# A change to a kernel

A Trainium2 kernel in raw Bass. Each change is traced through the code before it is run; then its result is given, and at the end why.

## The inputs

From the reference program:

~~~python
kernel_name = 'mk_gnn_resnorm_d2_gnn_r8_558a12'
~~~

The reference program's inputs, by name, type and shape:

~~~text
x: float32 [6250, 64]
src: int32 [200000]
dst: int32 [200000]
edge_type_50: int32 [200000]
L0_gnn_relation_emb: float32 [50, 64]
L0_gnn_fc_w: float32 [64, 128]
L0_gnn_fc_b: float32 [64]
L1_gnn_initial_weight: float32 [64, 64]
L1_gnn_w_ih: float32 [12288, 4096]
L1_gnn_w_hh: float32 [12288, 4096]
L1_gnn_b_ih: float32 [12288]
L1_gnn_b_hh: float32 [12288]
~~~

## The kernel

This version passes the check below. Parts that the changes do not touch are left out, as marked.

~~~python
from contextlib import ExitStack
import concourse.bass as bass
from concourse import mybir
ALU = mybir.AluOpType
ACT = mybir.ActivationFunctionType
AX = mybir.AxisListType.X
F32 = mybir.dt.float32
BF16 = mybir.dt.bfloat16
I32 = mybir.dt.int32
P = 128
NODES = 125
BIG = float(2.0 ** 100)
NO_SCORE = -float(2.0 ** 97)
# ... lines 14 to 19 left out
def loop(eng, lo, hi, step=1):
    return eng.bass.Fori(lo, hi, step, engines=(eng.engine,), hint_back_edge=True)
# ... lines 22 to 25 left out
def wait_pool(pool, tick, sem, value):
# ... lines 27 to 29 left out
    pool.sem_inc(tick, 1)
class Chain:
    def __init__(self, eng, sem, tick=None):
        self.eng, self.sem, self.tick, self.base, self.n = eng, sem, tick, 0, 0
    def __call__(self, ins):
        self.n += 1
        ins.then_inc(self.sem, 1)
        self.eng.wait_ge(self.sem, self.base + self.n)
    def mark(self, ins):
        self.n += 1
        ins.then_inc(self.sem, 1)
    def sync(self):
        self.eng.wait_ge(self.sem, self.base + self.n)
    def loop(self, hi, step, per, body):
        assert hi % step == 0
        before = self.base + self.n
        with loop(self.eng, 0, hi - step + 1, step) as i0:
            self.base, self.n = i0 * per + before, 0
            body(i0, step)
            self.eng.sem_inc(self.tick, 1)
            assert self.n == per * step, (self.n, per)
        self.base, self.n = before + hi * per, 0
BLOCK_BACK = 4
def blocks_from(eng, table, i0, n, top):
    _, v = eng.bass.values_load_multi_w_load_instructions(
        table[0:1, ds(i0 + BLOCK_LEAD - BLOCK_BACK, n + BLOCK_BACK)], engines=(eng.engine,), min_val=0, max_val=top,
        skip_runtime_bounds_check_because="the table is held below the number of blocks")
# ... lines 57 to 60 left out
def pipelined(eng, n, body, table=None, top=0, link=None):
    def steps(i0, count, flags):
        v = blocks_from(eng, table, i0, UNROLL if count == UNROLL else 0, top) if table is not None else None
        for u in range(count):
            body(i0 + u, u, flags(u), (lambda d, u=u: v[BLOCK_BACK + u - d]))
    steps(0, UNROLL, lambda u: (True, u >= 1, u >= 2, u >= 3))
    before = link.base + link.n if link else 0
    with loop(eng, UNROLL, n - UNROLL + 1, UNROLL) as i0:
# ... lines 69 to 73 left out
        link.base, link.n = (n - UNROLL) * PER_GROUP + before, 0
    steps(n, LAG, lambda u: (False, u < 1, u < 2, True))
PER_GROUP = 8
def gnn_kernel(nc, x, src, dst, typ, relT, fc_w, fc_b, w_ih, w_hh, h_col, h_mat, b_ih, b_hh, out):
    N, C = x.shape
    E = src.shape[0]
    R = relT.shape[1]
    NB = N // NODES
    assert NB * NODES == N and NODES <= P and NB % 10 == 0 and NB <= 64
    PS = 125
    ES = E // PS
    CUTS = [0, ES * 2 // 25, ES * 6 // 25, ES * 11 // 25, ES * 18 // 25, ES]
    HIDDEN = ES * 22 // 25
    assert PS * ES == E and all(c % 32 == 0 for c in CUTS + [HIDDEN])
# ... lines 88 to 95 left out
    W = 128
# ... lines 97 to 104 left out
    AB = 2 * NB + 2
    with ExitStack() as ctx:
# ... lines 107 to 111 left out
        tab_d = [nc.dram_tensor(f"tab{h}_d", (N, W), F32).ap() for h in range(2)]
        y_d = nc.dram_tensor("y_d", (N, C), F32).ap()
        gate_d = nc.dram_tensor("gate_d", (2 * RC, 512), F32).ap()
        iota_f = sb("iota_f", [P, 512])
# ... lines 116 to 118 left out
        x0 = sb("x0", [P, NB, C])
# ... lines 120 to 126 left out
        dis = sb("dis", [P, NB])
# ... lines 128 to 130 left out
        rec = rec_e[0:PS, 0:ES, :]
        row = sb("row", [PS, ES], I32)
        stage_row = sb("stage_row", [PS, 2, 16], I32)
        stage_rec = sb("stage_rec", [PS, 2, 16, 4], I32)
# ... lines 135 to 149 left out
        with ExitStack() as ph:
            def sb1(name, shape, dt=F32):
                return ph.enter_context(nc.sbuf_tensor(name, shape, dt))
            def ps1(name, shape, dt=F32):
                return ph.enter_context(nc.psum_tensor(name, shape, dt))
            def sem1(name):
                return ph.enter_context(nc.semaphore(name))
            iota_i = sb1("iota_i", [P, 512], I32)
            part_i = sb1("part_i", [P, 1], I32)
            part_f = sb1("part_f", [P, 1])
            tri = sb1("tri", [P, P])
            ones = sb1("ones", [P, P])
            idx_i = sb1("idx_i", [PS, 3, ES], I32)
            blk_b = sb1("blk_b", [PS, ES], BF16)
            one_b = sb1("one_b", [PS, ES], BF16)
            mask_b = sb1("mask_b", [PS, ES], BF16)
            mask_2 = sb1("mask_2", [PS, 2, max(b - a for a, b in zip(CUTS, CUTS[1:]))], BF16)
            cum = sb1("cum", [PS, 2, mask_2.shape[2]])
# ... lines 168 to 173 stand in the diff
            n_groups = sb1("n_groups", [P, NB])
            end_group = sb1("end_group", [P, NB])
            gb = sb1("gb", [P, NG])
            blank = sb1("blank", [P, 32, 4], I32)
            grp_dst = sb1("grp_dst", [GP, 4, GE], I32)
            grp_src = sb1("grp_src", [GP, 4, GE], I32)
            grp_f = sb1("grp_f", [GP, 4, GE])
            grp_hi = sb1("grp_hi", [GP, 4, GE])
            lowest = sb1("lowest", [GP, 4])
            highest = sb1("highest", [GP, 4])
            span = sb1("span", [GP, 1])
            dst_t = sb1("dst_t", [P, NGD, KT])
            dst_ti = sb1("dst_ti", [P, NGD, KT], I32)
            lo_t, hi_t = sb1("lo_t", [P, TD])[:], buf_b[:, 0:TD]
            win_f = sb1("win_f", [P, NGD])
            sw_f = sb1("sw_f", [P, 1])
            deg = sb1("deg", [P, NB])
            lo_hot = sb1("lo_hot", [P, 8, P], BF16)
            hi_hot = sb1("hi_hot", [P, 8, 64], BF16)
            h_sb = sb1("h_sb", [P, KC])
            ring = sb1("ring", [P, RING, 4, 512])
            gate_row = sb1("gate_row", [1, 2, 512])
            ps_small = ps1("ps_small", [P, 2, 256])
            ps_t = ps1("ps_t", [P, 2, 512])
            ps_gate = ps1("ps_gate", [1, 2, 512])
            ps_deg = ps1("ps_deg", [P, 512])
            iota_rdy, idx_ld, grp_ld, h_ld, x_ld = map(sem1, ("iota_rdy", "idx_ld", "grp_ld", "h_ld", "x_ld"))
            dv, blank_rdy, blank_st, grp_set = map(sem1, ("dv", "blank_rdy", "blank_st", "grp_set"))
            cnt_rdy, pre_rdy, row_rdy, rec_rdy = map(sem1, ("cnt_rdy", "pre_rdy", "row_rdy", "rec_rdy"))
            grp_rdy, tp_rdy, tp_used, lim_rdy, lim_t = map(sem1, ("grp_rdy", "tp_rdy", "tp_used", "lim_rdy", "lim_t"))
            piece_ld = [sem1(f"piece_ld{i}") for i in range(RING)]
# ... lines 205 to 210 stand in the diff
            @block.sync
            def _(sp):
                for i, v in enumerate((src, dst, typ)):
                    sp.dma_start(idx_i[:, i, :], v.rearrange("(p t) -> p t", p=PS)).then_inc(idx_ld, 16)
                sp.wait_ge(grp_set, 2)
                for v, t in ((dst, grp_dst), (src, grp_src)):
                    for c in range(4):
                        n = min(GP, GLAST - c * GP)
                        sp.dma_start(t[0:n, c, :], v[c * GP * GE:(c * GP + n) * GE].rearrange("(p e) -> p e", e=GE)
                                     ).then_inc(grp_ld, 16)
                    n = E - GLAST * GE
                    sp.dma_start(t[GLAST - 3 * GP:GLAST - 3 * GP + 1, 3, 0:n],
                                 v[GLAST * GE:E].rearrange("(p e) -> p e", p=1)).then_inc(grp_ld, 16)
                sp.dma_start(h_sb[:], h_col).then_inc(h_ld, 16)
                for start, end, c in parts:
                    sp.wait_ge(row_rdy, c + 1)
# ... lines 227 to 230 left out
                    with loop(sp, max(1, start // 32), end // 32) as b:
# ... lines 232 to 234 left out
            def _(pool):
# ... lines 236 to 240 left out
                pool.wait_ge(rec_rdy, 3)
                pool.wait_ge(blank_st, 16)
                for h in range(2):
                    scatter(pool, 0, h)
                for start, end, c in parts:
                    pool.wait_ge(row_rdy, c + 1)
                    with loop(pool, max(1, start // 32), end // 32) as b:
                        for h in range(2):
                            scatter(pool, b, h)
            @block.scalar
            def _(act):
                act.wait_ge(blank_rdy, 2)
                act.dma_start(rec_d.rearrange("(p t) f -> p t f", p=P).rearrange("p (a b) f -> p a (b f)", b=32),
                              blank[:].rearrange("p b f -> p (b f)").unsqueeze(1).broadcast_to([P, T1 // 32, 128])
                              ).then_inc(blank_st, 16)
                act.wait_ge(x_ld, 1)
                act.dma_start(x0[0:NODES], x.rearrange("(b p) c -> p b c", p=NODES)).then_inc(x_ld, 16)
# ... lines 258 to 263 stand in the diff
                    act.wait_ge(gate_cp, k + 1)
                    act.dma_start(gate_d[ds(k, 1), :], gate_row[:, s, :]).then_inc(gate_st[s], 16)
                def pieces(k, w, n):
                    for pc in range(PC):
                        wait(act, piece_used, k * PC + pc - RING + 1)
                        act.dma_start(ring[:, pc % RING].rearrange("p q c -> p (q c)"),
                                      w[ds(n, 1), pc].rearrange("a p q c -> (a p) (q c)")).then_inc(piece_ld[pc % RING], 16)
                def stream(k, w, n, s):
                    pieces(k, w, n)
                    if isinstance(k, int) and k == 0:
                        return
                    if not isinstance(k, int) or k > 2:
                        act.wait_ge(gate_st[s], (k - 1 - s) * 8)
                    evacuate(k - 1, s)
                for k in range(4):
                    stream(k, w_ih, k, (k - 1) % 2)
                with loop(act, 4, RC - 1, 2) as k:
                    for u in range(2):
                        stream(k + u, w_ih, k + u, (u - 1) % 2)
                with loop(act, 0, RC - 1, 2) as n:
# ... lines 284 to 291 left out
            def _(pe):
                pe.wait_ge(const_rdy, 1)
                pe.wait_ge(cnt_rdy, 1)
                pe.matmul(ps_small[0:PS, 0, 0:NB], lhsT=tri[0:PS, 0:PS], rhs=counts[:], start=True, stop=True)
                pe.matmul(ps_small[:, 1, 0:NB], lhsT=ones[0:PS, :], rhs=counts[:], start=True, stop=True
# ... lines 297 to 304 left out
                def chunk(k, s, tile=None):
                    for pc in range(PC):
# ... lines 307 to 309 left out
                        for q in range(4):
# ... lines 311 to 315 left out
                            if tile is not None:
                                for j in range(kc * HISTS // KC, (kc + 1) * HISTS // KC):
                                    count(tile + j, j % 8)
                def count(i, j, first=False, last=False):
# ... lines 320 to 324 left out
                with loop(pe, 2, K_HIST - 1, 2) as k0:
# ... lines 326 to 328 left out
                for c in range(4):
                    pe.transpose(ps_t[:, 0, c * GP:(c + 1) * GP], lowest[:, c:c + 1].broadcast_to([GP, P]),
                                 ident_f[0:GP, 0:GP])
                pe.transpose(ps_t[:, 1, 0:GP], span[:].broadcast_to([GP, P]), ident_f[0:GP, 0:GP]).then_inc(lim_t, 1)
                for j in range(8):
                    count(j, j, first=(j == 0))
                with loop(pe, K_HIST, 2 * RC - 1, 2) as k0:
# ... lines 336 to 338 left out
                with loop(pe, done, TD - 15, 8) as t0:
                    for j in range(8):
                        count(t0 + j, j)
                for j in range(8):
                    count(TD - 8 + j, j, last=(j == 7))
            @block.vector
            def _(dve):
                link = Chain(dve, dv, dtick1)
                def block_of(to, nodes):
                    link(dve.tensor_scalar(to, nodes, 2.0 ** 14 / NODES, 64.0, ALU.mult, ALU.add))
                    link(dve.tensor_scalar(to, to, 14, None, ALU.logical_shift_right))
                dve.memset(ones[:], 1.0)
                dve.memset(one_b[:], 1.0)
                dve.memset(pos, 0.0)
                dve.memset(gb[:], 0.0)
                link.mark(dve.memset(blank[:], 0))
                link.sync()
                dve.memset(blank[:, :, 0], PAD_LO).then_inc(blank_rdy, 2)
                dve.memset(x0[:], 0.0).then_inc(x_ld, 1)
                link(dve.memset(rec[:, :, 3], 0))
                dve.wait_ge(iota_rdy, 2)
                dve.tensor_copy(iota_b[:], iota_i[:, 0:256])
                dve.tensor_copy(iota_f[:], iota_i[:])
# ... lines 362 to 372 stand in the diff
                    for b in range(n):
# ... lines 374 to 380 stand in the diff
                link(dve.tensor_copy(n_groups_i[:], tot[:]))
                link(dve.tensor_scalar(n_groups_i[:], n_groups_i[:], 9, None, ALU.logical_shift_right))
                link(dve.tensor_copy(n_groups[:], n_groups_i[:]))
                link(dve.tensor_tensor_scan(end_group[:], ones[:, 0:NB], n_groups[:], 0.0, ALU.mult, ALU.add))
                link(dve.tensor_tensor(base[:], end_group[0:PS], n_groups[0:PS], ALU.subtract))
                link(dve.scalar_tensor_tensor(out=base[:], in0=base[:], scalar=float(GE), in1=ps_small[0:PS, 0, 0:NB],
                                              op0=ALU.mult, op1=ALU.add))
                def place(b0, n):
                    def mask(b):
                        link.mark(dve.tensor_scalar(mask_2[:, b % 2, 0:w], blk_b[:, t], iota_f[0:PS, ds(b0 + b, 1)], None,
                                                    ALU.is_equal))
                    def add():
                        link.mark(dve.tensor_tensor(pos[:, t], pos[:, t], cum[:, (b - 1) % 2, 0:w], ALU.add))
                    mask(0)
                    for b in range(n):
                        for_b = base[:, ds(b0 + b, 1)]
                        link.sync()
                        link.mark(dve.tensor_tensor_scan(cum[:, b % 2, 0:w], one_b[:, t], mask_2[:, b % 2, 0:w], for_b,
                                                         ALU.mult, ALU.add))
                        if b:
                            add()
# ... lines 402 to 404 left out
                        link(dve.tensor_scalar(for_b, cum[:, b % 2, w - 1:w], 1.0, None, ALU.mult))
                        link.mark(dve.tensor_tensor(cum[:, b % 2, 0:w], cum[:, b % 2, 0:w], mask_2[:, b % 2, 0:w], ALU.mult))
                    b = n
                    link.sync()
                    add()
                    link.sync()
                for c, (start, end) in enumerate(zip(CUTS, CUTS[1:])):
                    t, w = slice(start, end), end - start
                    link.loop(NB, 10, 5, place)
                    link(dve.tensor_scalar(row[:, t], pos[:, t], -1.0, None, ALU.add))
                    if c == 0:
                        dve.wait_ge(rec_rdy, 3)
                    link.mark(dve.tensor_scalar(idx_i[:, 0, t], row[:, t], P - 1, None, ALU.bitwise_and))
                    link(dve.tensor_scalar(idx_i[:, 1, t], row[:, t], 7, None, ALU.logical_shift_right))
                    dve.scalar_tensor_tensor(out=row[:, t], in0=idx_i[:, 0, t], scalar=float(T1), in1=idx_i[:, 1, t],
                                             op0=ALU.mult, op1=ALU.add).then_inc(row_rdy, 1)
                    if c == 0:
                        dve.wait_ge(grp_ld, 160)
                        link(dve.tensor_copy(grp_f[:], grp_dst[:]))
                        dve.sem_inc(grp_rdy, 1)
                        link(dve.tensor_copy(grp_hi[:], grp_src[:]))
                        dve.sem_inc(grp_rdy, 1)
# ... lines 427 to 431 left out
                def group(b0, n):
                    for b in range(n):
                        link(dve.scalar_tensor_tensor(out=gb[:], in0=iota_f[:, 0:NG], scalar=end_group[:, ds(b0 + b, 1)],
                                                      in1=gb[:], op0=ALU.is_ge, op1=ALU.add))
                link.loop(NB, 10, 1, group)
                link.mark(dve.memset(group_block[:, 0:BLOCK_LEAD], 0))
                link(dve.tensor_scalar(group_block[:, BLOCK_LEAD:], gb[:], float(NB - 1), None, ALU.min))
                link(dve.tensor_scalar(sw_f[:], end_group[:, NB - 1:NB], float(UNROLL - 1), None, ALU.add))
# ... lines 440 to 442 left out
                link(dve.tensor_scalar(n_extra[:], sw_f[:], -float(MIN_ROUNDS), None, ALU.add))
# ... lines 444 to 446 left out
                link(dve.scalar_tensor_tensor(out=grp_f[:], in0=grp_hi[:], scalar=float(NB), in1=grp_hi[:],
                                              op0=ALU.is_lt, op1=ALU.mult))
                link(dve.tensor_reduce(highest[:], grp_f[:], AX, ALU.max))
                link(dve.tensor_scalar(lowest[:], lowest[:], float(NB - 1), None, ALU.min))
                link(dve.tensor_tensor(highest[:], highest[:], lowest[:], ALU.subtract))
                link(dve.tensor_reduce(span[:], highest[:], AX, ALU.max))
                dve.sem_inc(lim_rdy, 1)
                block_of(dst_ti[:], dst_t[:])
                link(dve.tensor_copy(hi_t, dst_ti[:].rearrange("p g k -> p (g k)")))
                link(dve.scalar_tensor_tensor(out=lo_t, in0=hi_t, scalar=-float(NODES),
                                              in1=dst_t[:].rearrange("p g k -> p (g k)"), op0=ALU.mult, op1=ALU.add))
# ... lines 458 to 464 left out
                with loop(dve, 8, TD - 7, 8) as t0:
# ... lines 466 to 468 left out
                link.mark(dve.tensor_copy(win_f[:], ps_t[:, 0, 0:NGD]))
                link.mark(dve.tensor_copy(window0[:], ps_t[:, 0, 0:NGD]))
# ... lines 471 to 474 left out
                link(dve.tensor_scalar(n_sweeps[:], sw_f[:], 1.0, None, ALU.add))
                link(dve.scalar_tensor_tensor(out=rel_dst[:], in0=win_f[:].unsqueeze(2).broadcast_to([P, NGD, KT]),
                                              scalar=-float(NODES), in1=dst_t[:], op0=ALU.mult, op1=ALU.add))
                dve.wait_ge(hot_used, TD)
                link(dve.tensor_scalar(deg[:], ps_deg[:, 0:NB], 1.0, None, ALU.add))
                link(dve.tensor_copy(dis[:], deg[:]))
        tab = sb("tab", [P, NB, W])
# ... lines 482 to 487 left out
        cuts4 = [(b, min(b + 4, NB)) for b in range(0, NB, 4)]
        half_cut = cuts4[len(cuts4) // 2][0]
        class Project:
# ... lines 491 to 495 left out
                self.turned_rdy, self.copied, self.made, self.taken = (
                    ph.enter_context(nc.semaphore(f"{n}_{tag}")) for n in ("turned_rdy", "copied", "made", "taken"))
            def tensor(self, pe):
                def product(i, lo, hi):
                    pe.wait_ge(self.copied, i + 1)
                    wait(pe, self.taken, i - 1)
                    for b in range(lo, hi):
                        mm = pe.matmul(self.ps_a[:, i % 2, b - lo, 0:self.cols], lhsT=self.turned[0:self.k, i % 2, b - lo, :],
                                       rhs=self.rhs[0:self.k, 0:self.cols], start=True, stop=True)
                    mm.then_inc(self.made, 1)
                for i, (lo, hi) in enumerate(cuts4):
                    pe.wait_ge(self.ready, 1 if hi <= half_cut else 2)
                    wait(pe, self.copied, i - 1)
                    for b in range(lo, hi):
                        mm = pe.transpose(self.ps_e[0:self.k, i % 2, b - lo, :], self.src[:, b, 0:self.k], ident_f[:])
                    mm.then_inc(self.turned_rdy, 1)
# ... lines 512 to 519 stand in the diff
                                   ACT.Copy).then_inc(self.copied, 1)
                    if take and i:
                        self.take(act, take, i - 1)
                if take:
                    self.take(act, take, len(cuts4) - 1)
            def take(self, eng, take, i):
                lo, hi = cuts4[i]
                eng.wait_ge(self.made, i + 1)
                take(lo, hi, self.ps_a[:, i % 2, 0:hi - lo, 0:self.cols]).then_inc(self.taken, 1)
        class Tables:
            def __init__(self, ph, hop, rows_rdy):
                self.hop = hop
                self.a_all = ph.enter_context(nc.sbuf_tensor(f"a_all_{hop}", [P, NB, 2 * R], F32))
                self.project = Project(ph, hop, tab, p12, P, 2 * R, rows_rdy)
                self.tab_rdy, self.tab_st = (ph.enter_context(nc.semaphore(f"{n}_{hop}")) for n in ("tab_rdy", "tab_st"))
            def tensor(self, pe):
                self.project.tensor(pe)
            def scalar(self, act):
                self.project.scalar(act, lambda lo, hi, ps: act.activation(self.a_all[:, lo:hi, :], ps, ACT.Copy))
            def vector(self, dve, link):
                for half, (lo, hi) in enumerate(((0, half_cut), (half_cut, NB))):
                    dve.wait_ge(self.project.taken, len(cuts4) // 2 if half == 0 else len(cuts4))
                    a = self.a_all[:, lo:hi, 0:R]
                    dve.tensor_copy(tab[:, lo:hi, SC:SC + R], self.a_all[:, lo:hi, R:2 * R]).then_inc(self.tab_rdy, 1)
                    for j in range(3):
                        link(dve.tensor_copy(a_split[:, lo:hi, j, :], a))
                        if j < 2:
                            link(dve.tensor_tensor(a, a, a_split[:, lo:hi, j, :], ALU.subtract))
            def sync(self, sp):
                for half, (lo, hi) in enumerate(((0, half_cut), (half_cut, NB))):
                    sp.wait_ge(self.tab_rdy, half + 1)
                    sp.dma_start(tab_d[self.hop][lo * NODES:hi * NODES].rearrange("(b p) w -> p b w", p=NODES),
                                 tab[0:NODES, lo:hi, :]
                                 ).then_inc(self.tab_st, 16)
                sp.wait_ge(self.tab_st, 32)
        with ExitStack() as ph:
# ... lines 556 to 575 left out
            def _(sp):
                with loop(sp, HIDDEN // 32, ES // 32) as b:
# ... lines 578 to 580 left out
            def _(pool):
                with loop(pool, HIDDEN // 32, ES // 32) as b:
                    for h in range(2):
                        scatter(pool, b, h)
                for h in range(2):
                    pool.wait_ge(scattered[h], ES // 32 * 256)
# ... lines 587 to 594 left out
            def _(dve):
                link = Chain(dve, dv2)
                link(dve.memset(tab[:], 0.0))
                link(dve.tensor_copy(tab[:, :, 0:C], x0[:]))
                link(dve.memset(tab[:, :, ONE:ONE + 1], 1.0))
# ... lines 600 to 603 left out
                link.mark(dve.tensor_copy(p12[0:C, 0:R], ps_p[0:C, 0, 0:R]))
                link.mark(dve.tensor_copy(p12[0:C, R:2 * R], ps_p[0:C, 1, 0:R]))
                link.mark(dve.tensor_copy(p12[C:C + 1, R:2 * R], ps_p[C:C + 1, 2, 0:R]))
                link.sync()
                dve.sem_inc(rows_rdy, 2)
                dve.wait_ge(sq_rdy, 1)
                link(dve.reciprocal(dis[:], dis[:]))
                dve.wait_ge(ld2, 9 * 16)
                link(dve.tensor_tensor(g_sb[:], g_sb[:], b_sb[:], ALU.add))
                dve.tensor_tensor(rz[:], g_sb[:, 0, 0:2, :], g_sb[:, 1, 0:2, :], ALU.add).then_inc(s_rdy, 1)
                dve.wait_ge(rz_rdy, 1)
                link(dve.tensor_tensor(nn[:], rz[:, 0, :], g_sb[:, 1, 2, :], ALU.mult))
                dve.tensor_tensor(nn[:], nn[:], g_sb[:, 0, 2, :], ALU.add).then_inc(n_rdy, 1)
                dve.wait_ge(t_rdy, 1)
                link(dve.tensor_tensor(tmp[:], h0[:], nn[:], ALU.subtract))
                link(dve.tensor_tensor(tmp[:], tmp[:], rz[:, 1, :], ALU.mult))
                link(dve.memset(weight[:], 0.0))
                link(dve.tensor_tensor(weight[0:C, :], tmp[:], nn[:], ALU.add))
                tables.vector(dve, link)
            @block.scalar
            def _(act):
# ... lines 625 to 628 left out
                for m, b in enumerate((b_ih, b_hh)):
# ... lines 630 to 633 left out
                act.activation(dis[:], dis[:], ACT.Sqrt).then_inc(sq_rdy, 1)
# ... lines 635 to 656 left out
        for hop in range(2):
            with ExitStack() as ph:
# ... lines 659 to 664 left out
                if hop:
                    with ExitStack() as st:
                        rows_rdy, dvt = semh("rows_rdy"), semh("dvt")
                        tables = Tables(st, hop, rows_rdy)
                        with nc.Block() as block:
# ... lines 670 to 676 left out
                            def _(dve):
                                dve.sem_inc(rows_rdy, 2)
# ... lines 679 to 718 left out
                with nc.Block() as block:
                    @block.sync
                    def _(sp):
# ... lines 722 to 728 left out
                        with loop(sp, 1, rounds) as it:
# ... lines 730 to 732 left out
                    def _(pool):
# ... lines 734 to 749 left out
                        with loop(pool, 1, pool_n) as it:
# ... lines 751 to 753 left out
                    def _(pe):
                        def spread(g, p):
                            wait(pe, score_rdy, g + 1)
                            wait(pe, masked_rdy, g - 1)
                            for k in range(KT):
                                mm = pe.transpose(ps_s[:, p, k * P:(k + 1) * P],
                                                  score[:, p, k:k + 1].broadcast_to([P, P]), ident_f[:])
# ... lines 761 to 807 left out
                    def _(act):
                        def body(i, u, stages, _):
                            _, a, b, c = stages
                            p = (u - 1) % 2
                            if a:
# ... lines 813 to 817 left out
                                act.activation(lower[:, p, :], ps_hot[:, 0:GE], ACT.Copy, bias=-BIG, scale=BIG
# ... lines 819 to 824 left out
                            if b:
# ... lines 826 to 828 left out
                                act.activation(prob_t[:, q, :], masked[:, q, :], ACT.Exp, bias=m_neg[:, q:q + 1])
# ... lines 830 to 835 left out
                    def _(dve):
                        link = Chain(dve, dvh)
                        def body(i, u, stages, block_of):
                            z, a, b, c = stages
                            if b:
# ... lines 841 to 845 left out
                                dve.sem_inc(dtick, 1)
                                link.mark(dve.tensor_tensor_reduce(masked[:, p, :], lower[:, p, :], ps_s[:, p, :], 1.0,
                                                                   -3e38, ALU.add, ALU.max, m_group[:, p:p + 1]))
                            def one_hot(k, last=False):
                                if z:
                                    ins = dve.tensor_scalar(hot[:, u % 2, k, :], iota_b[:, 0:P],
                                                            lo_e[:, ds(i * KT + k, 1)], None, ALU.is_equal)
                                    if last:
                                        ins.then_inc(hot_rdy, 1)
# ... lines 855 to 858 left out
                            if b:
                                link.sync()
                                link.mark(dve.tensor_tensor(m_new[:, p:p + 1], m_run[:, ds(bb, 1)], m_group[:, p:p + 1],
                                                            ALU.max))
                            one_hot(2)
                            if b:
                                link.sync()
                                dve.tensor_tensor(m_diff[:, p, 0:1], m_run[:, ds(bb, 1)], m_new[:, p:p + 1], ALU.subtract)
                                dve.tensor_tensor(m_diff[:, p, 1:2], m_group[:, p:p + 1], m_new[:, p:p + 1], ALU.subtract)
                                dve.tensor_scalar(m_neg[:, p:p + 1], m_group[:, p:p + 1], -1.0, None, ALU.mult
                                                  ).then_inc(masked_rdy, 1)
                            one_hot(3, last=True)
                            if b:
                                wait(dve, masked_rdy, g + 1)
                                link.mark(dve.tensor_scalar(m_run[:, ds(bb, 1)], m_new[:, p:p + 1], 1.0, None, ALU.mult))
                            if a:
                                g, q = i - 1, (u - 1) % 2
                                wait(dve, x_rdy, g + 1)
                                for k in range(KT):
                                    ins = dve.scalar_tensor_tensor(
                                        out=picked[:, k, :], in0=iota_f[:, 0:R], scalar=typ_e[:, ds(g * KT + k, 1)],
                                        in1=ps_x[:, q, k * R:(k + 1) * R], op0=ALU.is_equal, op1=ALU.mult,
                                        accum_out=s_raw[:, q, k:k + 1])
                                    link.mark(ins)
                                wait(dve, s_spread, g - 1)
                                link.sync()
                                dve.scalar_tensor_tensor(out=score[:, q, :], in0=s_raw[:, q, :], scalar=0.2,
                                                         in1=s_raw[:, q, :], op0=ALU.mult, op1=ALU.max
                                                         ).then_inc(score_rdy, 1)
                            if c:
# ... lines 889 to 892 left out
                                link(dve.tensor_scalar(kept[:, q, :], sums_of, alpha[:, q, 0:1], None, ALU.mult))
                                dve.scalar_tensor_tensor(out=sums_of, in0=ps_g[:, q, 0:C + 1], scalar=alpha[:, q, 1:2],
                                                         in1=kept[:, q, :], op0=ALU.mult, op1=ALU.add
# ... lines 896 to 898 left out
                        emb = tab[:, :, 0:C]
# ... lines 900 to 902 left out
                        link(dve.tensor_tensor(sq[:], acc[:, :, 0:C], inv[:].unsqueeze(2).broadcast_to([P, NB, C]), ALU.mult))
                        link(dve.tensor_tensor(emb, emb, sq[:], ALU.add))
                        link(dve.tensor_tensor(sq[:], emb, emb, ALU.mult))
                        link(dve.tensor_reduce(inv[:], sq[:], AX, ALU.add))
# ... lines 907 to 909 left out
                        link(dve.tensor_tensor(emb, emb, inv[:].unsqueeze(2).broadcast_to([P, NB, C]), ALU.mult))
                        dve.sem_inc(dtick, 1)
        with ExitStack() as ph:
# ... lines 913 to 919 left out
            total = sbl("total", [P, AB, C])
            cen = acc[:, :, 0:C]
            ssq = tab[:, :, 0:C]
# ... lines 923 to 926 left out
            near = sbl("near", [P, 2, KT, 2 * NODES])
            var_rdy, sd_rdy = seml("var_rdy"), seml("sd_rdy")
            def layernorm(dve, link, n, lo=0, hi=NB):
                def wide(v):
                    return v[:, lo:hi].unsqueeze(2).broadcast_to([P, hi - lo, C])
                link(dve.tensor_reduce(mean[:, lo:hi], x0[:, lo:hi], AX, ALU.add))
                link(dve.tensor_scalar(mean[:, lo:hi], mean[:, lo:hi], 1.0 / C, None, ALU.mult))
                link(dve.tensor_tensor(cen[:, lo:hi], x0[:, lo:hi], wide(mean), ALU.subtract))
                link(dve.tensor_tensor(ssq[:, lo:hi], cen[:, lo:hi], cen[:, lo:hi], ALU.mult))
                link(dve.tensor_reduce(var[:, lo:hi], ssq[:, lo:hi], AX, ALU.add))
                dve.tensor_scalar(var[:, lo:hi], var[:, lo:hi], 1.0 / C, 1e-5, ALU.mult, ALU.add).then_inc(var_rdy, 1)
                dve.wait_ge(sd_rdy, n)
                link(dve.reciprocal(var[:, lo:hi], var[:, lo:hi]))
                link(dve.tensor_tensor(x0[:, lo:hi], cen[:, lo:hi], wide(var), ALU.mult))
            def root(act, n, lo=0, hi=NB):
                act.wait_ge(var_rdy, n)
                act.activation(var[:, lo:hi], var[:, lo:hi], ACT.Sqrt).then_inc(sd_rdy, 1)
            halves = ((0, half_cut), (half_cut, NB))
            with ExitStack() as st:
                x_rdy, y_rdy, y_st, dvy = map(seml, ("x_rdy", "y_rdy", "y_st", "dvy"))
                times_w = Project(st, "y", x0, weight, C, C, x_rdy)
                with nc.Block() as block:
# ... lines 949 to 967 stand in the diff
                    @block.sync
                    def _(sp):
                        for half, (lo, hi) in enumerate(halves):
                            sp.wait_ge(times_w.taken, len(cuts4) // 2 if half == 0 else len(cuts4))
                            sp.dma_start(y_d[lo * NODES:hi * NODES].rearrange("(b p) w -> p b w", p=NODES), y[0:NODES, lo:hi, :]
                                         ).then_inc(y_st, 16)
                        sp.wait_ge(y_st, 32)
            ps_g = psl("ps_gy", [P, 2, 512])
            near_rdy, summed, added, tick, dvl, fin_rdy, out_st = map(seml, (
                "near_rdy", "summed_y", "added_y", "tick_y", "dvl", "fin_rdy", "out_st"))
            staged = [seml(f"staged_y{h}") for h in range(2)]
            landed = [seml(f"landed_y{i}") for i in range(4)]
            dtick_l = seml("dtick_l")
            AHEAD = 5
            with nc.Block() as block:
                @block.sync
                def _(sp):
                    sweeps = sp.value_load(n_sweeps[0:1, 0:1], min_val=1, max_val=NB // 2 + 1)
                    with loop(sp, 0, sweeps) as w:
                        with loop(sp, 0, NGD // 8) as it:
                            for h in range(2):
# ... lines 989 to 997 stand in the diff
                    with loop(pool, 0, sweeps) as w:
                        with loop(pool, 0, NGD // 8) as it:
                            for h in range(2):
                                f0 = w * NGD + it * 8 + h * 4
                                wait_pool(pool, tick, summed, f0 - 3 + AHEAD)
                                wait_pool(pool, tick, staged[h], (w * (NGD // 8) + it) * 16 + 16)
                                for g in range(4):
                                    if g:
                                        wait_pool(pool, tick, summed, f0 + g - 3 + AHEAD)
                                    for k in range(KT):
                                        j = g * KT + k
                                        pool.indirect_dma_start(
                                            out=rows[:, g, k, :], out_offset=None, in_=y_d,
                                            in_offset=bass.IndirectOffsetOnAxis(ap=stage_idx[:, h, j:j + 1], axis=0)
                                        ).then_inc(landed[g], 16)
                @block.tensor
                def _(pe):
                    pe.sem_inc(summed, AHEAD)
                    sweeps = pe.value_load(n_sweeps[0:1, 0:1], min_val=1, max_val=NB // 2 + 1)
                    with loop(pe, 0, sweeps) as w:
                        with loop(pe, 0, NGD - 3, 4) as i0:
                            for u in range(4):
# ... lines 1020 to 1023 left out
                                for j in range(2):
                                    for k in range(KT):
                                        mm = pe.matmul(ps_g[0:NODES, u % 2, j * C:(j + 1) * C],
                                                       lhsT=near[:, u % 2, k, j * NODES:(j + 1) * NODES],
# ... lines 1028 to 1030 left out
                def _(dve):
                    link = Chain(dve, dvl)
                    dve.sem_inc(added, AHEAD)
                    sweeps = dve.value_load(n_sweeps[0:1, 0:1], min_val=1, max_val=NB // 2 + 1)
                    def windows(i, f, u):
                        dve.wait_ge(summed, f - 1 + AHEAD)
                        for k in range(KT):
                            ins = dve.tensor_scalar(near[:, u % 2, k, :], iota_f[:, 0:2 * NODES], rel_dst[:, ds(i, 1), k],
                                                    None, ALU.is_equal)
                        ins.then_inc(near_rdy, 1)
                    def add(i, f, w, u):
                        first = dve.value_load(window0[0:1, ds(i, 1)], min_val=0, max_val=NB - 1)
                        t = total[0:NODES, ds(first + w * 2, 2), :]
                        dve.wait_ge(summed, f + 1 + AHEAD)
                        dve.wait_ge(added, f + AHEAD)
                        dve.tensor_tensor(t, t, ps_g[0:NODES, u % 2, 0:2 * C].rearrange("p (j c) -> p j c", j=2), ALU.add).then_inc(added, 1)
                    with loop(dve, 0, sweeps) as w:
                        f0 = w * NGD
                        windows(0, f0, 0)
                        for u in range(1, 4):
                            windows(u, f0 + u, u)
                            add(u - 1, f0 + u - 1, w, u - 1)
                        with loop(dve, 4, NGD - 3, 4) as i0:
                            for u in range(4):
                                windows(i0 + u, f0 + i0 + u, u)
                                add(i0 + u - 1, f0 + i0 + (u - 1), w, u - 1)
                        add(NGD - 1, f0 + NGD - 1, w, 3)
                        dve.tensor_scalar(rel_dst[:], rel_dst[:], -2.0 * NODES, None, ALU.add).then_inc(dvl, 1)
# ... lines 1059 to 1073 stand in the diff
    from concourse.bass_utils import run_bass_kernel_spmd
    def turned(w):
        r, k = w.shape
        return np.ascontiguousarray(w.reshape(r // 512, 512, k // 512, 4, 128).transpose(0, 2, 4, 3, 1))
    a = {k: np.asarray(v) for k, v in inputs.items()}
    arrays = {
        "x": a["x"], "src": a["src"], "dst": a["dst"], "typ": a["edge_type_50"],
        "relT": np.ascontiguousarray(a["L0_gnn_relation_emb"].T),
        "fc_w": a["L0_gnn_fc_w"], "fc_b": np.ascontiguousarray(a["L0_gnn_fc_b"][:, None]),
        "w_ih": turned(a["L1_gnn_w_ih"]), "w_hh": turned(a["L1_gnn_w_hh"]),
        "h_col": np.ascontiguousarray(a["L1_gnn_initial_weight"].reshape(-1, 128).T),
        "h_mat": a["L1_gnn_initial_weight"],
        "b_ih": a["L1_gnn_b_ih"], "b_hh": a["L1_gnn_b_hh"],
    }
    nc = bacc.Bacc("TRN2", target_bir_lowering=False, num_devices=1)
    args = [nc.dram_tensor(k, v.shape, mybir.dt.from_np(v.dtype), kind="ExternalInput").ap() for k, v in arrays.items()]
# ... lines 1090 to 1093 left out
~~~

## The check

Each version is built for the chip and then run in the instruction-level simulator with its race detector on. The run must end, and the outputs must be finite and agree with the reference within bounds. A version can fail by a data race, a semaphore race, a deadlock, NaN or inf, wrong values, a read of memory that it has not written, or a refusal by the build. The simulator fills memory that was never written with NaN and refuses most reads of bytes that still belong to an earlier tile.

## Change 1, to the kernel above

~~~diff
--- before.py
+++ after.py
@@ -168,6 +168,9 @@
             buf_b = sb1("buf_b", [P, max(ES, TD)])
             pos = buf_b[0:PS, 0:ES]
             counts = sb1("counts", [PS, NB])
+            junk_b = cum[:].rearrange("p a b -> p (a b)").bitcast(BF16)[:, 0:ES]
+            half_off = sb1("half_off", [P, NB])
+            sides = sb1("sides", [PS, NB + 1])
             base = sb1("base", [PS, NB])
             tot = sb1("tot", [P, NB])
             n_groups_i = sb1("n_groups_i", [P, NB], I32)
@@ -205,6 +208,8 @@
             piece_used, gate_cp = sem1("piece_used"), sem1("gate_cp")
             gate_st = [sem1(f"gate_st{i}") for i in range(2)]
             dtick1 = sem1("dtick1")
+            blk_rdy, side_rdy = sem1("blk_rdy"), sem1("side_rdy")
+            BY_DVE = NB // 10 // 2 * 10
             hot_rdy, hot_used = sem1("hot_rdy"), sem1("hot_used")
             parts = [(a, min(b, HIDDEN), c) for c, (a, b) in enumerate(zip(CUTS, CUTS[1:]))]
             block = ph.enter_context(nc.Block())
@@ -258,6 +263,11 @@
                 act.wait_ge(idx_ld, 48)
                 act.activation(rec[:, :, 1], idx_i[:, 1, :], ACT.Copy).then_inc(rec_rdy, 1)
                 act.activation(rec[:, :, 2], idx_i[:, 2, :], ACT.Copy).then_inc(rec_rdy, 1)
+                act.wait_ge(blk_rdy, 1)
+                for b in range(BY_DVE, NB):
+                    act.activation(junk_b, blk_b[:], ACT.Sign, bias=half_off[0:PS, b:b + 1],
+                                   accum_out=sides[:, b:b + 1]).then_inc(side_rdy, 1)
+                    act.wait_ge(side_rdy, b + 1 - BY_DVE)
                 def evacuate(k, s):
                     act.wait_ge(piece_used, (k + 1) * PC)
                     act.activation(gate_row[:, s, :], ps_gate[:, s, :], ACT.Copy).then_inc(gate_cp, 1)
@@ -362,11 +372,14 @@
                 link(dve.tensor_copy(part_f[:], part_i[:]))
                 link.mark(dve.tensor_scalar(ident_f[:], iota_f[:, 0:P], part_f[:], None, ALU.is_equal))
                 link.mark(dve.tensor_scalar(ident_b[:], iota_f[:, 0:P], part_f[:], None, ALU.is_equal))
+                link.mark(dve.tensor_scalar(half_off[:], iota_f[:, 0:NB], -1.0, 0.5, ALU.mult, ALU.add))
+                link.mark(dve.memset(sides[:, NB:NB + 1], -float(ES)))
                 link(dve.tensor_scalar(tri[:], iota_f[:, 0:P], part_f[:], None, ALU.is_gt))
                 dve.sem_inc(const_rdy, 1)
                 dve.wait_ge(idx_ld, 48)
                 block_of(row[:], idx_i[:, 0, :])
                 link(dve.tensor_copy(blk_b[:], row[:]))
+                dve.sem_inc(blk_rdy, 1)
                 dve.scalar_tensor_tensor(out=rec[:, :, 0], in0=row[:], scalar=-float(NODES), in1=idx_i[:, 0, :],
                                          op0=ALU.mult, op1=ALU.add).then_inc(rec_rdy, 1)
                 def count(b0, n):
@@ -374,7 +387,10 @@
                         link(dve.scalar_tensor_tensor(
                             out=mask_b[:], in0=blk_b[:], scalar=iota_f[0:PS, ds(b0 + b, 1)], in1=one_b[:],
                             op0=ALU.is_equal, op1=ALU.mult, accum_out=counts[:, ds(b0 + b, 1)]))
-                link.loop(NB, 10, 1, count)
+                link.loop(BY_DVE, 10, 1, count)
+                dve.wait_ge(side_rdy, NB - BY_DVE)
+                link(dve.tensor_tensor(counts[:, BY_DVE:NB], sides[:, BY_DVE:NB], sides[:, BY_DVE + 1:NB + 1], ALU.subtract))
+                link(dve.tensor_scalar(counts[:, BY_DVE:NB], counts[:, BY_DVE:NB], 0.5, None, ALU.mult))
                 dve.sem_inc(cnt_rdy, 1)
                 dve.wait_ge(pre_rdy, 1)
                 link(dve.tensor_scalar(tot[:], ps_small[:, 1, 0:NB], float(GE - 1), None, ALU.add))
@@ -512,8 +528,10 @@
                     if i:
                         product(i - 1, *cuts4[i - 1])
                 product(len(cuts4) - 1, *cuts4[-1])
-            def scalar(self, act, take=None):
+            def scalar(self, act, take=None, then=None):
                 for i, (lo, hi) in enumerate(cuts4):
+                    if then and i == then[0]:
+                        then[1]()
                     act.wait_ge(self.turned_rdy, i + 1)
                     wait(act, self.made, i - 1)
                     act.activation(self.turned[0:self.k, i % 2, 0:hi - lo, :], self.ps_e[0:self.k, i % 2, 0:hi - lo, :],
@@ -949,19 +967,29 @@
                     @block.vector
                     def _(dve):
                         link = Chain(dve, dvy)
+                        left = iter(range(len(cuts4)))
+                        spare = iter(range(len(cuts4) // 2 - 1))
+                        def take_next():
+                            i = next(left, None)
+                            if i is not None:
+                                times_w.take(dve, lambda lo, hi, ps: dve.tensor_tensor(
+                                    y[:, lo:hi, :], ps, dis[:, lo:hi].unsqueeze(2).broadcast_to([P, hi - lo, C]), ALU.mult), i)
+                        def woven(ins):
+                            link(ins)
+                            if next(spare, None) is not None:
+                                take_next()
                         for n, (lo, hi) in enumerate(halves):
-                            link(dve.tensor_tensor(x0[:, lo:hi], x0[:, lo:hi], tab[:, lo:hi, 0:C], ALU.add))
-                            layernorm(dve, link, n + 1, lo, hi)
+                            step = woven if n else link
+                            step(dve.tensor_tensor(x0[:, lo:hi], x0[:, lo:hi], tab[:, lo:hi, 0:C], ALU.add))
+                            layernorm(dve, step, n + 1, lo, hi)
                             dve.sem_inc(x_rdy, 1)
-                        for i in range(len(cuts4)):
-                            times_w.take(dve, lambda lo, hi, ps: dve.tensor_tensor(
-                                y[:, lo:hi, :], ps, dis[:, lo:hi].unsqueeze(2).broadcast_to([P, hi - lo, C]), ALU.mult), i)
+                        for i in cuts4:
+                            take_next()
                         dve.memset(total[:], 0.0)
                     @block.scalar
                     def _(act):
-                        for n, (lo, hi) in enumerate(halves):
-                            root(act, n + 1, lo, hi)
-                        times_w.scalar(act)
+                        root(act, 1, *halves[0])
+                        times_w.scalar(act, then=(len(cuts4) // 2, lambda: root(act, 2, *halves[1])))
                     @block.tensor
                     def _(pe):
                         times_w.tensor(pe)
@@ -989,9 +1017,11 @@
                                 sp.wait_ge(summed, w * NGD + it * 8 + (h * 4 - 4 + AHEAD))
                                 sp.dma_start(stage_idx[:, h, :], src_cols[:, ds(it * 8 + h * 4, 4), :]
                                              .rearrange("p g k -> p (g k)")).then_inc(staged[h], 16)
-                    sp.wait_ge(fin_rdy, 1)
-                    sp.dma_start(out.rearrange("(b p) c -> p b c", p=NODES), x0[0:NODES]).then_inc(out_st, 16)
-                    sp.wait_ge(out_st, 16)
+                    for n, (lo, hi) in enumerate(halves):
+                        sp.wait_ge(fin_rdy, n + 1)
+                        sp.dma_start(out[lo * NODES:hi * NODES].rearrange("(b p) c -> p b c", p=NODES),
+                                     x0[0:NODES, lo:hi, :]).then_inc(out_st, 16)
+                    sp.wait_ge(out_st, 32)
                 @block.gpsimd
                 def _(pool):
                     sweeps = pool.value_load(n_sweeps[0:1, 0:1], min_val=1, max_val=NB // 2 + 1)
@@ -1059,15 +1089,18 @@
                         dve.wait_ge(dvl, w + 1)
                         dve.sem_inc(dtick_l, 1)
                     link.base = sweeps
-                    link(dve.tensor_tensor(y[:], y[:], total[:, 0:NB, :], ALU.add))
-                    link(dve.tensor_tensor(y[:], y[:], dis[:].unsqueeze(2).broadcast_to([P, NB, C]), ALU.mult))
-                    link(dve.tensor_scalar(y[:], y[:], 0.0, None, ALU.max))
-                    link(dve.tensor_tensor(x0[:], x0[:], y[:], ALU.add))
-                    layernorm(dve, link, 3)
-                    dve.sem_inc(fin_rdy, 1)
+                    for n, (lo, hi) in enumerate(halves):
+                        v = y[:, lo:hi]
+                        link(dve.tensor_tensor(v, v, total[:, lo:hi, :], ALU.add))
+                        link(dve.tensor_tensor(v, v, dis[:, lo:hi].unsqueeze(2).broadcast_to([P, hi - lo, C]), ALU.mult))
+                        link(dve.scalar_tensor_tensor(out=x0[:, lo:hi], in0=v, scalar=0.0, in1=x0[:, lo:hi],
+                                                      op0=ALU.max, op1=ALU.add))
+                        layernorm(dve, link, 3 + n, lo, hi)
+                        dve.sem_inc(fin_rdy, 1)
                 @block.scalar
                 def _(act):
-                    root(act, 3)
+                    for n, (lo, hi) in enumerate(halves):
+                        root(act, 3 + n, lo, hi)
 def kernel(**inputs):
     import numpy as np
     import concourse.bacc as bacc
~~~

### Trace

1. Diff, in order.
- Phase 1 allocations: `junk_b` is a bf16 view of `cum`; new `half_off` [P,NB] and `sides` [PS,NB+1]; semaphores `blk_rdy`, `side_rdy`; constant `BY_DVE`.
- ACT, phase 1: NB-BY_DVE `Sign` activations with accumulator outputs into `sides`.
- DVE, phase 1: writes `half_off` and the last column of `sides`, increments `blk_rdy`, counts only blocks below BY_DVE, and derives the rest from `sides`.
- `Project.scalar` gains a `then` hook.
- y stage: takes are woven into the second-half layernorm; ACT runs the second root inside `times_w.scalar`.
- Last block: layernorm, roots and output DMA run in halves, with relu and residual add fused.

2. Does `junk_b` fit in `cum`? `cum` is [PS, 2, w] fp32 with w the widest cut. The cuts 11→18 and 18→25 are 7/25 of ES, so the bitcast view has 4·7/25·ES = 28/25·ES bf16 elements, above the ES taken. It fits.

3. Can ACT overwrite live `cum` data? The printed users of `cum` are in `place`, which follows `dve.wait_ge(side_rdy, NB - BY_DVE)`. Each of the NB-BY_DVE activations increments once at completion, so that value means that all junk writes are finished. Between activations, `act.wait_ge(side_rdy, b + 1 - BY_DVE)` waits for 1, 2, ..., NB-BY_DVE, so writes to the same junk bytes are ordered too.

4. Are ACT's inputs written first? `half_off` and `sides[:, NB:NB+1]` are marked on the chain, then `link(... tri ...)` waits for the count that includes them. `blk_b` is linked, and only then does `dve.sem_inc(blk_rdy, 1)` run. ACT waits for 1. `iota_f`, read by `half_off`, was written on DVE before the linked `part_f` copy; the Trainium skill gives the Vector queue as strict FIFO, and that wait comes between. The bias is a [125,1] fp32 SBUF pointer, and the output is SBUF bf16: both legal. Sign is among the shipped functions. The accumulator output is fp32.

5. Is the arithmetic right? The bias for block b is 0.5-b, so blk-b+0.5 is positive for blk≥b and negative otherwise, never 0. With G(b) the number ≥b, `sides[b]` = 2G(b)-ES. For b=NB, G=0 gives -ES, the memset value. Adjacent differences times 0.5 give G(b)-G(b+1), the count. Block ids are under 64, exact in bf16; sums are small integers, exact in fp32. Taking NB=40 as a sample, BY_DVE=20: DVE writes columns 0..19 in trips i0=0 and 10, and the subtraction writes 20..39 from sides 20..39 and 21..40. All columns are covered before `cnt_rdy`.

6. Does the shorter chain loop keep its count? The loop leaves base at before+20·1, exactly the increments issued by two trips of ten. The two following links add one each. Does anything wait on an absolute value of `dtick1`? No printed line does; the lines left out cannot be examined.

7. Can phase 1 deadlock? ACT waits for `blk_rdy`, which DVE reaches after `iota_rdy` and `idx_ld`. DVE then waits for ACT, whose earlier waits are `blank_rdy`, `x_ld` and `idx_ld`, all raised before. ACT's gate DMAs come later, but DVE needs none of them to reach `side_rdy`. There is no cycle.

8. y stage with NB=40: ten groups, `half_cut`=20. DVE finishes half 0 after root 1 and raises `x_rdy` to 1. PE may then transpose groups 0..4. DVE's first woven step is the x0 add for half 1, then take 0 waiting for made≥1. PE product 0 needs copied≥1; ACT copy 0 needs turned_rdy≥1. Take 1 needs made≥2. Take 2 needs product 2, which needs copied≥3 and taken≥1. Take 3 needs product 3 in PE trip 4, after transpose 4 (ready 1, since hi=20≤20), copied≥4 and taken≥2. ACT copies 0..4 all precede the hook at i=5. `spare` has 10//2-1=4 entries, so DVE stops taking here; take 4 would need product 4, in trip 5 behind ready 2, and is not requested.

9. Does the second root meet its producer? DVE issues `var_rdy` 2 after the four takes and waits for `sd_rdy` 2. ACT at i=4 needs turned_rdy 5 and made 3, both available. At i=5 it first runs root 2, then waits for turned_rdy 6. DVE raises `x_rdy` to 2 and PE trip 5 proceeds. The remaining six takes follow: product 4 in trip 5, and so on; the last, product 9, needs taken≥8. For an odd total, 13 groups, `half_cut`=24 and five takes need product 4 in trip 5, whose hi=24 is still inside. The seams close.

10. Are data ordered in the woven part? Woven takes read `ps_a[i%2]` after `made`, and PE reuses the slot only after taken≥i-1. They write `y` in half 0; the layernorm writes x0, cen, ssq, mean and var in half 1. PE reads x0 of half 0 only. ACT's root 2 touches var columns 20..39 only. The layernorm reads no `y`. Where `y` is allocated is in left-out lines, so an alias with other scratch cannot be tested. SP's first-half DMA waits for taken 5, which means groups 0..4; `total` is zeroed after all takes.

11. Last block: the dvl wait for the last sweep precedes the first read of `total`, and `link.base = sweeps` matches one increment per sweep. Fused op: (v max 0)+x0, equal to the removed relu followed by add. Layernorm numbers 3 and 4 match roots 3 and 4, since the y stage left var_rdy and sd_rdy at 2. `fin_rdy` 1 and 2 follow linked x0 writes; SP reads half 0 while DVE changes half 1, in disjoint columns. Two output DMAs share `out_st`, but only the full 32 is waited for, so partial counts do not matter.

12. Weighing: no printed line leads to a fault. Space growth is about 8·NB+4 bytes per partition, small. The riskiest new access is ACT's junk write over `cum`, closed by `dve.wait_ge(side_rdy, NB - BY_DVE)`; the tightest ordering is take 3 before root 2, closed by the limit of L//2-1 spare takes. The forecast is that the version passes, with the unseen placement of `y` as the residual risk.

Verdict before the run: it passes the check (chance of passing: 86 in 100).

### Result

The version passed the check.

## Why change 1 passed

A near version deadlocked:

~~~text
DeadlockException: Deadlock detected!
simulate(): machine quiescent with 9 timeline(s) still parked — deadlock:
  Core 0: PE waits for DVE, DVE waits for PE.
  The program has branches, so an instruction said to be still to come may never run.
  Core 0: PE is stuck at I-10656 (EventSemaphore, just before kernel.py:526): x_rdy (Sem220) is 1 and must be >= 2. DVE I-10536 (EventSemaphore, just before kernel.py:974) would add 1, but comes 8 instructions after I-10525, where DVE is stuck.
[cut]
~~~

From that version to this one:

~~~diff
--- before.py
+++ after.py
@@ -969,4 +969,5 @@
                         link = Chain(dve, dvy)
                         left = iter(range(len(cuts4)))
+                        spare = iter(range(len(cuts4) // 2 - 1))
                         def take_next():
                             i = next(left, None)
@@ -976,5 +977,6 @@
                         def woven(ins):
                             link(ins)
-                            take_next()
+                            if next(spare, None) is not None:
+                                take_next()
                         for n, (lo, hi) in enumerate(halves):
                             step = woven if n else link
~~~

The easiest break is in the woven second-half layernorm of the y stage. There DVE takes finished groups before it raises `x_rdy` to 2. PE issues `product(i - 1, ...)` in trip i only after that trip's own `pe.wait_ge(self.ready, 1 if hi <= half_cut else 2)`. With L = `len(cuts4)`, trips 0 to L//2-1 pass on `x_rdy` 1 and yield products 0 to L//2-2. Product L//2-1 sits in trip L//2, behind the wait for 2. So exactly L//2-1 takes are safe before the second `dve.sem_inc(x_rdy, 1)`.

`spare = iter(range(len(cuts4) // 2 - 1))`, tested in `woven`, allows exactly that many. The near version called `take_next()` after each of the eight woven steps: the x0 add and seven linked instructions in `layernorm`. Its message shows PE at "x_rdy (Sem220) is 1 and must be >= 2", while the DVE increment lies 8 instructions after I-10525. The message does not name the semaphore DVE waits on; it is likely `made`, in take L//2-1. The rule comes from the code and the message: a wait must not need work that the same engine releases only later.

The ACT hook also fits: `root(act, 2, ...)` runs at i = L//2, after all the copies that the allowed takes need.

On a chip. No chip run of this version is shown, and a pass in the simulator leaves that open.

The trace in hindsight. The forecast was right. Steps 8 and 9 decided it: they run the takes against PE's one-trip lag and find that take 4, at ten groups, would need product 4 behind ready 2. The 13-group case recounts too: six groups in the first half, five spare takes, and product 4 in trip 5 with hi = 24. Steps 5, 6, 8, 9 and 10 use a sample NB of 40; the bound L//2-1 holds for any of the allowed sizes. Steps 6 and 10 leave doubts on left-out lines: other uses of `dtick1` and the placement of `y`. The pass shows that neither fails in the simulator.

To carry over. When consumer steps are woven into a producer's code before it signals, count how many items the other engine can finish on the signals already given, including its one-trip lag, and compare that with the number consumed early.
